# A change to a kernel

A Trainium2 kernel in raw Bass. Each change is traced through the code before it is run; then its result is given, and at the end why.

## The inputs

The reference program's inputs, by name, type and shape:

~~~text
L0_attn_a_x: float32 [16, 256, 128]
L0_attn_a_ln1_g: float32 [2, 128]
L0_attn_a_ln1_b: float32 [2, 128]
L0_attn_a_wq: float32 [2, 128, 1024]
L0_attn_a_wk: float32 [2, 128, 1024]
L0_attn_a_wv: float32 [2, 128, 1024]
L0_attn_a_mem_k: float32 [2, 16, 32, 64]
L0_attn_a_mem_v: float32 [2, 16, 32, 64]
L0_attn_a_pre_proj: float32 [2, 16, 16]
L0_attn_a_post_proj: float32 [2, 16, 16]
L0_attn_a_wo: float32 [2, 1024, 128]
L0_attn_a_bo: float32 [2, 128]
L0_attn_a_ln2_g: float32 [2, 128]
L0_attn_a_ln2_b: float32 [2, 128]
L0_attn_a_w1: float32 [2, 128, 512]
L0_attn_a_b1: float32 [2, 512]
L0_attn_a_w2: float32 [2, 512, 128]
L0_attn_a_b2: float32 [2, 128]
L0_attn_b_Wq: float32 [128, 128]
L0_attn_b_Wk: float32 [128, 128]
L0_attn_b_Wv: float32 [128, 128]
L0_attn_b_Wo: float32 [128, 128]
L0_attn_b_Wg: float32 [128, 128]
L0_attn_b_bg: float32 [128]
L0_ffn_router_w: float32 [8, 128]
L0_ffn_w1: float32 [8, 128, 512]
L0_ffn_b1: float32 [8, 512]
L0_ffn_w2: float32 [8, 512, 128]
L0_ffn_b2: float32 [8, 128]
~~~

## The kernel

This version passes the check below. Parts that the changes do not touch are left out, as marked.

~~~python
from contextlib import ExitStack
import concourse.bass as bass
from concourse import mybir
ALU = mybir.AluOpType
ACT = mybir.ActivationFunctionType
F32 = mybir.dt.float32
P = 128
B, T, D = 16, 256, 128
TT = T // P
H, DH, MKV, TOPK = 16, 64, 32, 64
DEPTH = 2
NC_H = H * DH // P
J = MKV + T
FC = 4 * D // P
ROWS = P // H
TILES = T // ROWS
HALF = TILES // TT
PAIR = 4
STEPS = 2 * PAIR
WI = [MKV + P, J]
EPS = 1e-5
MASKED = -(2.0 ** 126)
TAKEN = -3.0e38
DR, XS, ES = 4, 6, 4
def width(t):
    return ROWS * (t + 1) + MKV
def key_chunks(w):
    return [(j, min(P, w - j)) for j in range(0, w, P)]
class Turns:
    def __init__(self, names, banks):
        self.at = {name: n for n, name in enumerate(names)}
        self.banks = banks
    def bank(self, name):
        return self.at[name] % self.banks
    def full(self, name):
        return self.at[name] // self.banks + 1
    def free(self, name):
        return self.at[name] // self.banks
def wait(eng, sem, value):
    if value > 0:
        eng.wait_ge(sem, value)
def side_plan():
    plan = {t: [] for t in range(TILES)}
    for n in range(4):
        plan[2 + n].append(("av1", n))
    for h in range(H):
        plan[6 + h // 4].append(("dots1", h))
    plan[9].append(("wo1", 0))
    plan[12].append(("turn_ff", 0))
    plan[14] += [("up", 0), ("up", 1)]
    plan[16].append(("down", 0))
    for n in range(4):
        plan[18 + n].append(("av0", n))
    plan[22].append(("wo0", 0))
    plan[22].append(("turn_qkv", 0))
    for c in range(NC_H):
        plan[24 + c // 4].append(("qk", c))
    for h in range(H):
        plan[26 + h // 8].append(("dots0", h))
    for n in range(6):
        plan[28 + n // 2].append(("v", n))
    return plan
ADD_WO1, BRING, ADD_DOWN, STATS_QKV, KMEM, ADD_WO0 = 12, 14, 18, 20, 22, 24
PLAN = side_plan()
FIRST_JOBS = [("turn_qkv", 0)] + [("qk", c) for c in range(NC_H)] + [("dots0", h) for h in range(H)] \
    + [("v", n) for n in range(6)]
LAST_JOBS = [("av1", n) for n in range(4)] + [("wo1", 0), ("turn_ff", 0), ("up", 0), ("up", 1), ("down", 0)]
SIDE_BANKS = 4
def takes_bank(job):
    return not (job[0] in ("av0", "av1") and job[1] % 2)
def side_turns(jobs_of_steps):
    return Turns([(s,) + job for s, jobs in jobs_of_steps for job in jobs if takes_bank(job)], SIDE_BANKS)
def program(nc, a, out):
    with ExitStack() as ctx:
        def sb(name, shape, where=None):
            return (where or ctx).enter_context(nc.sbuf_tensor(name, shape, F32))
        def sem(name):
            return ctx.enter_context(nc.semaphore(name))
        x = sb("x", [P, B + 2, TT * D])
        ident = sb("ident", [P, P])
        minus_half = sb("minus_half", [P, TT])
        ones = sb("ones", [1, P])
        mv = sb("mv", [P, 2, TT, 2])
        bst = sb("bst", [P, TT, 6])
        rstd = sb("rstd", [P, 2, TT])
        shift = sb("shift", [P, 2, TT])
        vare = sb("vare", [P, TT])
        s_load = sem("s_load")
        s_set = sem("s_set")
        s_diag = sem("s_diag")
        s_out = sem("s_out")
        s_tail = sem("s_tail")
        s_mask = sem("s_mask")
        banks = [ctx.enter_context(nc.psum_tensor(f"bank{i}", [P, 512], F32)) for i in range(8)]
        attention(nc, a, x, ident, minus_half, ones, mv, bst, rstd, shift, vare, banks, s_load, s_set, s_diag)
        tail(nc, a, x, ident, minus_half, mv, bst, rstd, vare, banks, s_tail, s_mask)
        with nc.Block() as block:
            @block.sync
            def _(sp):
                sp.dma_start(out.rearrange("b (t p) d -> p b t d", p=P),
                             x[:, 1:B + 1, :].rearrange("p b (t d) -> p b t d", t=TT)).then_inc(s_out, 16)
                sp.wait_ge(s_out, 16)
def attention(nc, a, x, ident, minus_half, ones, mv, bst, rstd, shift, vare, banks, s_load, s_set, s_diag):
    with ExitStack() as ctx:
        def sb(name, shape):
            return ctx.enter_context(nc.sbuf_tensor(name, shape, F32))
        sems = []
        def sem(name):
            s = ctx.enter_context(nc.semaphore(name))
            sems.append(s)
            return s
        wq = sb("wq", [P, DEPTH, H * DH])
        wk = sb("wk", [P, DEPTH, H * DH])
        wv = sb("wv", [P, DEPTH, H * DH])
        wo = sb("wo", [P, DEPTH, NC_H, D])
        w1 = sb("w1", [P, DEPTH, FC * P])
        w2 = sb("w2", [P, DEPTH, FC, D])
        gains = sb("gains", [P, 4, DEPTH])
        b1 = sb("b1", [P, DEPTH, FC])
        bo = sb("bo", [1, DEPTH, D])
        b2 = sb("b2", [1, DEPTH, D])
        pre = sb("pre", [P, DEPTH, P])
        post = sb("post", [P, DEPTH, H * ROWS])
        own = sb("own", [P, ROWS])
        stack = sb("stack", [P, 2, DEPTH, H])
        causal = sb("causal", [P, ROWS])
        z = sb("z", [P, 2, TT * D])
        xh = sb("xh", [P, TT * D])
        xnT = sb("xnT", [P, MKV + T])
        qT = sb("qT", [P, NC_H, T])
        kmem = sb("kmem", [P, DEPTH, NC_H, MKV])
        kT = sb("kT", [P, NC_H, J])
        v = sb("v", [P, 2, 3, H * DH])
        dots = [sb(f"dots{i}", [P, H, WI[i]]) for i in range(TT)]
        gathered = sb("gathered", [P, DR, J])
        mixed = sb("mixed", [P, XS, J])
        left = sb("left", [P, 2, J])
        top = sb("top", [P, XS, TOPK])
        nmax = sb("nmax", [P, XS])
        e = sb("e", [P, ES, J])
        total = sb("total", [P, 2])
        rtotal = sb("rtotal", [P, 2])
        spost = sb("spost", [P, 2, H * ROWS])
        pT = [[sb(f"pT{i}{c}", [n, H, P]) for c, (_, n) in enumerate(key_chunks(WI[i]))] for i in range(TT)]
        oT = sb("oT", [P, NC_H, P])
        gT = sb("gT", [P, FC, T])
        mix_bank, post_bank, side_bank = banks[0:2], banks[2:4], banks[4:8]
        with nc.Block() as block:
            @block.sync
            def _(sp):
                loads = [
                    (x[:, 1:3, :].rearrange("p b (t d) -> p b t d", t=TT),
                     a["x"][0:2].rearrange("b (t p) d -> p b t d", p=P)),
                    (x[:, 3:B + 1, :].rearrange("p b (t d) -> p b t d", t=TT),
                     a["x"][2:B].rearrange("b (t p) d -> p b t d", p=P)),
                    (wq[:, :, :], a["wq"].rearrange("l p n -> p l n")),
                    (wk[:, :, :], a["wk"].rearrange("l p n -> p l n")),
                    (wv[:, :, :], a["wv"].rearrange("l p n -> p l n")),
                    (gains[:, :, :], a["gains"]),
                    (b1[:, :, :], a["b1"]),
                    (bo[:, :, :], a["bo"][None, :, :]),
                    (b2[:, :, :], a["b2"][None, :, :]),
                ]
                for l in range(DEPTH):
                    loads.append((wo[:, l, :, :], a["wo"][l].rearrange("(c p) n -> p c n", p=P)))
                    loads.append((w2[:, l, :, :], a["w2"][l].rearrange("(c p) n -> p c n", p=P)))
                    loads.append((w1[:, l, :], a["w1"][l]))
                    for hh in range(2):
                        loads.append((kmem[hh * DH:(hh + 1) * DH, l, :, :],
                                      a["mem_kT"][l].rearrange("(c hh) d m -> hh d c m", hh=2)[hh]))
                for to, source in loads:
                    sp.dma_start(to, source).then_inc(s_load, 16)
                for n, name in enumerate(("pre", "post")):
                    for i in range(ROWS):
                        sp.dma_start(stack[i * H:(i + 1) * H, n, :, :], a[name].rearrange("l h k -> h l k")) \
                          .then_inc(s_diag, 16)
                sp.wait_ge(s_load, 16 * len(loads))
                sp.wait_ge(s_diag, 16 * 2 * ROWS)
            @block.gpsimd
            def _(pool):
                pool.memset(ident[:, :], 0.0).then_inc(s_set, 1)
                pool.memset(own[:, :], 1.0).then_inc(s_set, 1)
                pool.memset(causal[:, :], 0.0).then_inc(s_set, 1)
                pool.memset(ones[:, :], 1.0).then_inc(s_set, 1)
                pool.memset(minus_half[:, :], -0.5).then_inc(s_set, 1)
                pool.wait_ge(s_set, 3)
                pool.affine_select(out=ident[:, :], in_=ident[:, :], compare_op=ALU.not_equal, fill=1.0, base=0,
                                   pattern=[[-1, P]], channel_multiplier=1).then_inc(s_set, 1)
                pool.affine_select(out=causal[:, :], in_=causal[:, :], compare_op=ALU.is_ge, fill=MASKED, base=0,
                                   pattern=[[-H, ROWS]], channel_multiplier=1).then_inc(s_set, 1)
                pool.affine_select(out=own[:, :], in_=own[:, :], compare_op=ALU.is_ge, fill=0.0, base=0,
                                   pattern=[[-H, ROWS]], channel_multiplier=1).then_inc(s_set, 1)
                pool.wait_ge(s_set, 8)
                pool.affine_select(out=own[:, :], in_=own[:, :], compare_op=ALU.is_ge, fill=0.0, base=H - 1,
                                   pattern=[[H, ROWS]], channel_multiplier=-1).then_inc(s_set, 1)
            @block.vector
            def _(dve):
                for buf in (z[:, :, :], xnT[:, 0:MKV], x[:, 0, :], x[:, B + 1, :], v[:, :, :, :]):
                    dve.memset(buf, 0.0)
                for half in pT:
                    for chunk in half:
                        dve.memset(chunk[:, :, :], 0.0)
                dve.wait_ge(s_set, 9)
                dve.wait_ge(s_diag, 16 * 2 * ROWS)
                for l in range(DEPTH):
                    dve.tensor_tensor(pre[:, l, :].rearrange("p (i k) -> p i k", i=ROWS),
                                      stack[:, 0, l, None, :].broadcast_to([P, ROWS, H]),
                                      own[:, :, None].broadcast_to([P, ROWS, H]), ALU.mult)
                    dve.tensor_tensor(post[:, l, :].rearrange("p (k i) -> p k i", i=ROWS),
                                      stack[:, 1, l, :, None].broadcast_to([P, H, ROWS]),
                                      own[:, None, :].broadcast_to([P, H, ROWS]), ALU.mult)
        s_gath = [sem(f"s_gath{i}") for i in range(DR)]
        s_vmem = sem("s_vmem")
        s_kmem = sem("s_kmem")
        s_mix = sem("s_mix")
        s_x = sem("s_x")
        s_masked = sem("s_masked")
        s_max = sem("s_max")
        s_dve = sem("s_dve")
        s_nmax = sem("s_nmax")
        s_e = sem("s_e")
        s_r = sem("s_r")
        s_spost = sem("s_spost")
        s_post = sem("s_post")
        s_p = sem("s_p")
        s_full = [sem(f"s_full{i}") for i in range(SIDE_BANKS)]
        s_free = [sem(f"s_free{i}") for i in range(SIDE_BANKS)]
        s_xin = sem("s_xin")
        s_stats = sem("s_stats")
        s_pool = sem("s_pool")
        s_norm = sem("s_norm")
        def run(jobs_of_steps, ln_order, tiles, x_done, x_new):
            turns = Turns([(s,) + job for s, jobs in jobs_of_steps for job in jobs if takes_bank(job)], SIDE_BANKS)
            now = {s: (s % PAIR) // 2 for s, _ in jobs_of_steps}
            done = {s: ((s - 1) % PAIR) // 2 for s, _ in jobs_of_steps}
            coming = {s: ((s + 1) % PAIR) // 2 for s, _ in jobs_of_steps}
            def acquire(pe, s, job):
                b = turns.bank((s,) + job)
                wait(pe, s_free[b], turns.free((s,) + job))
                return side_bank[b], s_full[b]
            def filled(eng, s, job):
                b = turns.bank((s,) + job)
                eng.wait_ge(s_full[b], turns.full((s,) + job))
                return side_bank[b], s_free[b]
            def emptied(eng, s, job):
                if (s,) + job in turns.at:
                    eng.wait_ge(s_free[turns.bank((s,) + job)], turns.full((s,) + job))
            def vmems(s):
                return sum(1 for r, jobs in jobs_of_steps if ("v", 5) in jobs and r <= s)
            kmems = vmems
            def pool_kmem(pool, s):
                if (s, "dots1", H - 1) in turns.at:
                    filled(pool, s, ("dots1", H - 1))
                pool.tensor_copy(kT[:, :, 0:MKV], kmem[:, coming[s], :, :]).then_inc(s_kmem, 1)
            def sp_vmem(sp, s):
                emptied(sp, s, ("v", 1))
                sp.dma_start(v[0:MKV, (s + 1) % 2, 0, :].rearrange("m (h d) -> m h d", h=H),
                             a["mem_v"][coming[s]].rearrange("h m d -> m h d")).then_inc(s_vmem, 16)
            def norms(s, kind):
                return ln_order.index((s, kind)) + 1
            def pe_dots(pe, s, half, h):
                bank, full = acquire(pe, s, (f"dots{half}", h))
                if h == 0:
                    emptied(pe, s if half == 0 else s - 1, ("qk", NC_H - 1))
                    wait(pe, s_kmem, kmems(s if half == 0 else s - 1))
                lo = DH * (h % 2)
                nc.tensor.matmul(bank[:, 0:WI[half]], qT[lo:lo + DH, h // 2, half * P:(half + 1) * P],
                                 kT[lo:lo + DH, h // 2, 0:WI[half]], start=True, stop=True).then_inc(full, 1)
            def pe_av(pe, s, half, n, stream):
# ... lines 270 to 272 left out
                if n == 0 and tiles:
                    wait(pe, s_p, TILES * s + (HALF if half == 0 else 0))
                if n == 0 and half == 0:
                    emptied(pe, s - 1, ("v", 5))
# ... lines 277 to 288 left out
            def pe_wo(pe, s, half, layer):
                bank, full = acquire(pe, s, (f"wo{half}", 0))
                emptied(pe, s, (f"av{half}", 2))
                for c in range(NC_H):
                    nc.tensor.matmul(bank[:, 0:D], oT[:, c, :], wo[:, layer, c, :], start=(c == 0), stop=False)
                nc.tensor.matmul(bank[:, 0:D], ones[0:1, :], bo[0:1, layer, :], start=False, stop=True) \
                    .then_inc(full, 1)
            def pe_turn(pe, s, name, kind):
                bank, full = acquire(pe, s, (name, 0))
                pe.wait_ge(s_norm, norms(s, kind))
                for t in range(TT):
                    last = nc.tensor.transpose(bank[:, t * P:(t + 1) * P], xh[:, t * D:(t + 1) * D], ident[:, :])
                last.then_inc(full, 1)
            def pe_up(pe, s, n, layer):
                bank, full = acquire(pe, s, ("up", n))
                emptied(pe, s, ("turn_ff", 0))
                for c in range(2):
                    f = (2 * n + c) * P
                    last = nc.tensor.matmul(bank[:, c * T:(c + 1) * T], w1[:, layer, f:f + P], xnT[:, MKV:J],
                                            start=True, stop=True)
                last.then_inc(full, 1)
            def pe_down(pe, s, layer):
                bank, full = acquire(pe, s, ("down", 0))
                emptied(pe, s, ("up", 1))
                for t in range(TT):
                    for c in range(FC):
                        nc.tensor.matmul(bank[:, t * D:(t + 1) * D], gT[:, c, t * P:(t + 1) * P], w2[:, layer, c, :],
                                         start=(c == 0), stop=False)
                    last = nc.tensor.matmul(bank[:, t * D:(t + 1) * D], ones[0:1, :], b2[0:1, layer, :],
                                            start=False, stop=True)
                last.then_inc(full, 1)
            def pe_qk(pe, s, c, layer):
                bank, full = acquire(pe, s, ("qk", c))
                emptied(pe, s, ("turn_qkv", 0))
                nc.tensor.matmul(bank[:, 0:T], wq[:, layer, c * P:(c + 1) * P], xnT[:, MKV:J], start=True, stop=True)
                nc.tensor.matmul(bank[:, T:2 * T], wk[:, layer, c * P:(c + 1) * P], xnT[:, MKV:J],
                                 start=True, stop=True).then_inc(full, 1)
            def pe_v(pe, s, n, layer):
                r, cols = n // 2, slice((n % 2) * 512, (n % 2 + 1) * 512)
                m = min(P, J - r * P)
                bank, full = acquire(pe, s, ("v", n))
                nc.tensor.matmul(bank[0:m, :], xnT[:, r * P:r * P + m], wv[:, layer, cols],
                                 start=True, stop=True).then_inc(full, 1)
            def pe_side(pe, s, name, n):
                if name == "dots1":
                    pe_dots(pe, s, 1, n)
                elif name == "dots0":
                    pe_dots(pe, s, 0, n)
                elif name == "av1":
                    pe_av(pe, s, 1, n, (s - 1) % 2)
                elif name == "av0":
                    pe_av(pe, s, 0, n, s % 2)
                elif name == "wo1":
# ... lines 342 to 356 left out
            def pe_mix(pe, n):
                w, bank = width(n % TILES), mix_bank[n % 2]
                pe.wait_ge(s_gath[n % DR], 16 * (n // DR + 1))
                wait(pe, s_x, n - 1)
                nc.tensor.matmul(bank[:, 0:w], pre[:, now[n // TILES], :], gathered[:, n % DR, 0:w],
                                 start=True, stop=True).then_inc(s_mix, 1)
            def pe_post(pe, n):
                pe.wait_ge(s_spost, n + 1)
                wait(pe, s_p, n - 1)
                for k, (j, m) in enumerate(key_chunks(width(n % TILES))):
                    last = nc.tensor.matmul(post_bank[n % 2][0:m, k * P:(k + 1) * P], e[:, n % ES, j:j + m],
                                            spost[:, n % 2, :], start=True, stop=True)
                last.then_inc(s_post, 1)
            def act_side(act, s, name, n):
                if name in ("wo0", "wo1", "down") or not takes_bank((name, n + 1)) and n % 2 == 0:
                    return
                if name in ("av0", "av1"):
                    bank, free = filled(act, s, (name, n - 1))
                    act.copy(oT[:, 2 * (n - 1):2 * (n - 1) + 4, :].rearrange("p c i -> p (c i)"), bank[:, :]) \
                       .then_inc(free, 1)
                    return
                bank, free = filled(act, s, (name, n))
                if name in ("dots0", "dots1"):
                    half = int(name[4])
                    act.copy(dots[half][:, n, :], bank[:, 0:WI[half]]).then_inc(free, 1)
                elif name in ("turn_ff", "turn_qkv"):
                    row, layer = (2, done[s]) if name == "turn_ff" else (0, coming[s])
                    act.activation(xnT[:, MKV:J], bank[:, 0:T], ACT.Identity, bias=gains[:, row + 1, layer:layer + 1],
                                   scale=gains[:, row, layer:layer + 1]).then_inc(free, 1)
                elif name == "up":
                    for c in range(2):
                        f = 2 * n + c
                        last = act.activation(gT[:, f, :], bank[:, c * T:(c + 1) * T], ACT.Gelu,
                                              bias=b1[:, done[s], f:f + 1])
                    last.then_inc(free, 1)
                elif name == "qk":
                    act.mul(qT[:, n, :], bank[:, 0:T], float(DH) ** -0.5)
                    act.copy(kT[:, n, MKV:J], bank[:, T:2 * T]).then_inc(free, 1)
                elif name == "v":
                    r, m = n // 2, min(P, J - n // 2 * P)
                    act.copy(v[0:m, (s + 1) % 2, r, (n % 2) * 512:(n % 2 + 1) * 512], bank[0:m, :]).then_inc(free, 1)
            def act_copy(act, n):
                w = width(n % TILES)
                act.wait_ge(s_mix, n + 1)
                wait(act, s_r, n + 1 - XS)
                act.copy(mixed[:, n % XS, 0:w], mix_bank[n % 2][:, 0:w]).then_inc(s_x, 1)
            def act_exp(act, n):
                w = width(n % TILES)
                act.wait_ge(s_nmax, n + 1)
                if w <= TOPK:
                    wait(act, s_r, n - 1)
                    act.activation(e[:, n % ES, 0:w], mixed[:, n % XS, 0:w], ACT.Exp, bias=nmax[:, n % XS:n % XS + 1],
                                   accum_out=total[:, n % 2:n % 2 + 1]).then_inc(s_e, 1)
                else:
                    act.activation(e[:, n % ES, 0:w], mixed[:, n % XS, 0:w], ACT.Exp,
                                   bias=nmax[:, n % XS:n % XS + 1]).then_inc(s_e, 1)
            def act_probs(act, n):
                t = n % TILES
                half, at = t // HALF, ROWS * (t % HALF)
                act.wait_ge(s_post, n + 1)
                for k, (j, m) in enumerate(key_chunks(width(t))):
                    last = act.copy(pT[half][k][0:m, :, at:at + ROWS],
                                    post_bank[n % 2][0:m, k * P:(k + 1) * P].rearrange("p (h i) -> p h i", i=ROWS))
                last.then_inc(s_p, 1)
            chain = [0]
            def link(ins):
                ins.then_inc(s_dve, 1)
                chain[0] += 1
                return chain[0]
            def dve_own(dve):
                dve.wait_ge(s_dve, chain[0])
            late = []
            def dve_inverse(dve, n):
                wait(dve, s_spost, n - 1)
                dve.reciprocal(rtotal[:, n % 2:n % 2 + 1], total[:, n % 2:n % 2 + 1]).then_inc(s_r, 1)
            def dve_top(dve, tiles_at_once):
                w = {n: width(n % TILES) for n in tiles_at_once}
                at = {}
                for n in tiles_at_once:
                    dve.wait_ge(s_masked, n + 1)
                    wait(dve, s_nmax, n + 1 - XS)
                    dve.max(top[:, n % XS, 0:8], mixed[:, n % XS, 0:w[n]]).then_inc(s_max, 1)
                while late:
                    n = late.pop(0)
                    dve.wait_ge(s_e, n + 1)
                    dve_inverse(dve, n)
                picky = [n for n in tiles_at_once if w[n] > TOPK]
                for r in range(8, TOPK, 8):
                    for n in picky:
                        if r == 8:
                            dve.wait_ge(s_max, n + 1)
                        else:
                            dve.wait_ge(s_dve, at[n])
                        source = mixed[:, n % XS, 0:w[n]] if r == 8 else left[:, n % 2, 0:w[n]]
                        at[n] = link(dve.match_replace(left[:, n % 2, 0:w[n]], top[:, n % XS, r - 8:r], source, TAKEN))
                    for n in picky:
                        dve.wait_ge(s_dve, at[n])
                        at[n] = link(dve.max(top[:, n % XS, r:r + 8], left[:, n % 2, 0:w[n]]))
                for n in picky:
                    dve.wait_ge(s_e, n + 1)
                    dve.wait_ge(s_dve, at[n])
                    at[n] = link(dve.scalar_tensor_tensor(
                        out=e[:, n % ES, 0:w[n]], in0=mixed[:, n % XS, 0:w[n]], scalar=top[:, n % XS, TOPK - 1:TOPK],
                        in1=e[:, n % ES, 0:w[n]], op0=ALU.is_ge, op1=ALU.mult, accum_out=total[:, n % 2:n % 2 + 1]))
                for n in tiles_at_once:
                    if n in picky:
                        dve.wait_ge(s_dve, at[n])
                        dve_inverse(dve, n)
                    else:
                        late.append(n)
            def dve_stats(dve, s, kind, source):
                k = norms(s, kind) - 1
                for t in range(TT):
                    link(dve.bn_stats(bst[:, t, :], source[:, t * D:(t + 1) * D]))
                dve_own(dve)
                for t in range(TT):
                    last = dve.bn_aggr(mv[:, k % 2, t, :], bst[:, t, :])
                last.then_inc(s_stats, 1)
                dve.wait_ge(s_stats, k + 1)
            def dve_wo(dve, s, half, stream):
                bank, free = filled(dve, s, (f"wo{half}", 0))
                part = z[:, stream, half * D:(half + 1) * D]
                dve.tensor_tensor(part, part, bank[:, 0:D], ALU.add).then_inc(free, 1)
            def dve_down(dve, s):
                stream = (s - 1) % 2
                bank, free = filled(dve, s, ("down", 0))
                dve.tensor_tensor(z[:, stream, :], z[:, stream, :], bank[:, 0:TT * D], ALU.add).then_inc(free, 1)
                if done[s] == DEPTH - 1:
                    emptied(dve, s, ("down", 0))
                    here = x[:, bass.ds(x_done(s), 1), :]
                    link(dve.tensor_tensor(here, here, z[:, stream:stream + 1, :], ALU.add))
            pooled = [0]
            def pool_link(pool, ins):
                ins.then_inc(s_pool, 1)
                pooled[0] += 1
                pool.wait_ge(s_pool, pooled[0])
            def pool_bring(pool, s):
                if (s, "turn_ff", 0) in turns.at:
                    filled(pool, s, ("turn_ff", 0))
                pool.tensor_copy(xh[:, None, :], x[:, bass.ds(x_new(s), 1), :]).then_inc(s_xin, 1)
            def pool_norm(pool, s, kind, source, to):
                k = norms(s, kind) - 1
                m = mv[:, k % 2, :, :]
                before = {"ff": (s - 1, "turn_qkv", 0), "qkv": (s, "turn_ff", 0)}.get(kind)
                if before in turns.at:
                    filled(pool, before[0], before[1:])
                pool.wait_ge(s_stats, k + 1)
                pool_link(pool, pool.tensor_scalar(vare[:, :], m[:, :, 1], 1.0, EPS, ALU.mult, ALU.add))
                pool_link(pool, pool.tensor_tensor(rstd[:, k % 2, :], vare[:, :], minus_half[:, :], ALU.pow))
                pool_link(pool, pool.tensor_tensor(shift[:, k % 2, :], m[:, :, 0], rstd[:, k % 2, :], ALU.mult))
                for t in range(TT):
                    last = pool.tensor_scalar(to[:, t * D:(t + 1) * D], source[:, t * D:(t + 1) * D],
                                              rstd[:, k % 2, t:t + 1], shift[:, k % 2, t:t + 1], ALU.mult, ALU.subtract)
                last.then_inc(s_norm, 1)
                pool.wait_ge(s_norm, k + 1)
            def pool_nmax(pool, n):
                pool.wait_ge(s_max, n + 1)
                wait(pool, s_e, n + 1 - XS)
                pool.tensor_scalar(nmax[:, n % XS:n % XS + 1], top[:, n % XS, 0:1], -1.0, 1.0, ALU.mult, ALU.mult) \
                    .then_inc(s_nmax, 1)
            def pool_mask(pool, n):
                w = width(n % TILES)
                pool.wait_ge(s_x, n + 1)
                edge = mixed[:, n % XS, w - ROWS:w]
                pool.tensor_tensor(edge, edge, causal[:, :], ALU.add).then_inc(s_masked, 1)
            def pool_spost(pool, n):
                pool.wait_ge(s_r, n + 1)
                wait(pool, s_post, n - 1)
                pool.tensor_scalar(spost[:, n % 2, :], post[:, now[n // TILES], :], rtotal[:, n % 2:n % 2 + 1], 1.0,
                                   ALU.mult, ALU.mult).then_inc(s_spost, 1)
            with nc.Block() as block:
                @block.sync
                def _(sp):
                    if not tiles and ("v", 1) in jobs_of_steps[0][1]:
                        sp_vmem(sp, jobs_of_steps[0][0])
                    for n in range(tiles):
                        s, t = n // TILES, n % TILES
                        if t == 0:
                            emptied(sp, s - 1, ("dots0", H - 1))
                        if t == HALF:
                            emptied(sp, s, ("dots1", H - 1))
                        wait(sp, s_mix, n + 1 - DR)
                        i = ROWS * (t % HALF)
                        if t == 4 and s > 0:
                            sp_vmem(sp, s - 1)
                        sp.dma_start(gathered[:, n % DR, 0:width(t)],
                                     dots[t // HALF][i:i + ROWS, :, 0:width(t)]).then_inc(s_gath[n % DR], 16)
                    if tiles:
                        sp_vmem(sp, STEPS - 1)
                    wait(sp, s_vmem, 16 * vmems(STEPS))
                @block.tensor
                def _(pe):
                    if not tiles:
                        for s, jobs in jobs_of_steps:
                            for name, k in jobs:
                                pe_side(pe, s, name, k)
                        return
                    for n in range(4):
                        pe_mix(pe, n)
                    for n in range(0, tiles, 2):
                        if n:
                            pe_post(pe, n - 2)
                            pe_post(pe, n - 1)
                        if n + 4 < tiles:
                            pe_mix(pe, n + 4)
                            pe_mix(pe, n + 5)
                        for name, k in PLAN[n % TILES] + PLAN[n % TILES + 1]:
                            pe_side(pe, n // TILES, name, k)
                    pe_post(pe, tiles - 2)
                    pe_post(pe, tiles - 1)
                @block.scalar
                def _(act):
                    if not tiles:
                        for s, jobs in jobs_of_steps:
                            for name, k in jobs:
                                act_side(act, s, name, k)
                        return
                    for n in range(4):
                        act_copy(act, n)
                    for n in range(0, tiles, 2):
                        act_exp(act, n)
                        act_exp(act, n + 1)
                        if n:
                            act_probs(act, n - 2)
                            act_probs(act, n - 1)
                        if n + 4 < tiles:
                            act_copy(act, n + 4)
                            act_copy(act, n + 5)
                        for name, k in PLAN[n % TILES] + PLAN[n % TILES + 1]:
                            act_side(act, n // TILES, name, k)
                    act_probs(act, tiles - 2)
                    act_probs(act, tiles - 1)
                def dve_finish(dve, s, at=None):
                    if at in (None, ADD_WO1):
                        dve_wo(dve, s, 1, (s - 1) % 2)
                        emptied(dve, s, ("wo1", 0))
                        dve_stats(dve, s, "ff", z[:, (s - 1) % 2, :])
                    if at in (None, ADD_DOWN):
                        dve_down(dve, s)
                def dve_prepare(dve, s, at=None):
                    if at in (None, ADD_DOWN) and (s, "new") in ln_order:
                        dve.wait_ge(s_xin, sum(1 for r, kind in ln_order if kind == "new" and r <= s))
                        dve_stats(dve, s, "new", xh)
                    if at in (None, STATS_QKV):
                        if (s, "new") in ln_order:
                            dve.wait_ge(s_norm, norms(s, "new"))
                        dve_stats(dve, s, "qkv", z[:, (s + 1) % 2, :])
                @block.vector
                def _(dve):
                    for s, jobs in jobs_of_steps:
                        if not tiles:
                            if ("wo1", 0) in jobs:
                                dve_finish(dve, s)
                            else:
                                dve_prepare(dve, s)
                            continue
                        for t in range(0, TILES, 2):
                            dve_finish(dve, s, t)
                            dve_prepare(dve, s, t)
                            if t == ADD_WO0:
                                dve_wo(dve, s, 0, s % 2)
                            dve_top(dve, (TILES * s + t, TILES * s + t + 1))
                def pool_finish(pool, s, at=None):
                    if at in (None, ADD_WO1):
                        pool_norm(pool, s, "ff", z[:, (s - 1) % 2, :], xh)
                def pool_prepare(pool, s, at=None):
                    if (s, "new") in ln_order:
                        if at in (None, BRING):
                            pool_bring(pool, s)
                        if at in (None, ADD_DOWN):
                            pool_norm(pool, s, "new", xh, z[:, (s + 1) % 2, :])
                    if at in (None, STATS_QKV):
                        pool_norm(pool, s, "qkv", z[:, (s + 1) % 2, :], xh)
                    if at in (None, KMEM):
                        pool_kmem(pool, s)
                @block.gpsimd
                def _(pool):
                    if tiles:
                        for n in range(4):
                            pool_mask(pool, n)
                    for s, jobs in jobs_of_steps:
                        if not tiles:
                            if ("wo1", 0) in jobs:
                                pool_finish(pool, s)
                            else:
                                pool_prepare(pool, s)
                            continue
                        for t in range(0, TILES, 2):
                            n = TILES * s + t
                            if n:
                                pool_spost(pool, n - 2)
                                pool_spost(pool, n - 1)
                            pool_nmax(pool, n)
                            pool_nmax(pool, n + 1)
                            if n + 4 < tiles:
                                pool_mask(pool, n + 4)
                                pool_mask(pool, n + 5)
                            pool_finish(pool, s, t)
                            pool_prepare(pool, s, t)
                    if tiles:
                        pool_spost(pool, tiles - 2)
                        pool_spost(pool, tiles - 1)
            for used in sems:
                nc.sync.sem_clear(used)
            nc.all_engine_barrier(sem_only=True)
        run([(-1, FIRST_JOBS)], [(-1, "new"), (-1, "qkv")], 0, None, lambda s: 1)
        step_jobs = [job for t in range(TILES) for job in PLAN[t]]
        order = [(first + s, kind) for first in range(0, STEPS, PAIR)
                 for s, kind in ((0, "ff"), (0, "new"), (0, "qkv"), (1, "ff"), (1, "qkv"), (2, "ff"), (2, "qkv"),
                                 (3, "ff"), (3, "new"), (3, "qkv"))]
        with nc.Fori(0, B * PAIR // (2 * STEPS)) as turn:
            def slot(s):
                return turn * (2 * STEPS // PAIR) + (2 * (s // PAIR) + {0: 0, 3: 1}[s % PAIR])
            run([(s, step_jobs) for s in range(STEPS)], order, TILES * STEPS, slot, lambda s: slot(s) + 2)
        run([(STEPS, LAST_JOBS)], [(STEPS, "ff")], 0, lambda s: B, None)
EXPERTS, HIDDEN = 8, 512
CAPACITY = int(T * 2.0 / EXPERTS) + 1
HC = HIDDEN // P
GROUP = 8
LH, LD = 16, D // 16
LGROUP = 8
ROWG = 4
PAD = ROWG * LD + LD
LEPS = 1e-6
class Tail:
    def __init__(self, nc, ctx, x, ident, minus_half, mv, bst, rstd, vare):
        self.nc, self.x, self.ident, self.minus_half = nc, x, ident, minus_half
        self.mv, self.bst, self.rstd, self.vare = mv, bst, rstd, vare
        self.xh = ctx.enter_context(nc.sbuf_tensor("xh2", [P, 2, TT * D], F32))
        self.xnT = ctx.enter_context(nc.sbuf_tensor("xnT2", [P, 2, T], F32))
        names = ("s_agg", "s_stat", "s_vare", "s_rstd", "s_tok", "s_turned", "s_xnT")
        self.sems = [ctx.enter_context(nc.semaphore(name)) for name in names]
        self.agg, self.stat, self.var, self.rs, self.tok, self.turned, self.done = self.sems
    def dve_stats(self, dve, i, slot):
        wait(dve, self.stat, i)
        for t in range(TT):
            last = dve.bn_stats(self.bst[:, t, :], self.x[:, bass.ds(slot, 1), t * D:(t + 1) * D]
                                .rearrange("p o d -> p (o d)"))
        last.then_inc(self.agg, 1)
        dve.wait_ge(self.agg, i + 1)
        wait(dve, self.rs, i - 1)
        for t in range(TT):
            last = dve.bn_aggr(self.mv[:, i % 2, t, :], self.bst[:, t, :])
        last.then_inc(self.stat, 1)
    def pool_rstd(self, pool, i):
        pool.wait_ge(self.stat, i + 1)
        pool.tensor_scalar(self.vare[:, :], self.mv[:, i % 2, :, 1], 1.0, EPS, ALU.mult, ALU.add) \
            .then_inc(self.var, 1)
        pool.wait_ge(self.var, i + 1)
        wait(pool, self.tok, i - 1)
        pool.tensor_tensor(self.rstd[:, i % 2, :], self.vare[:, :], self.minus_half[:, :], ALU.pow) \
            .then_inc(self.rs, 1)
        pool.wait_ge(self.rs, i + 1)
    def dve_norm(self, dve, i, slot):
        dve.wait_ge(self.rs, i + 1)
        dve.wait_ge(self.stat, i + 1)
        wait(dve, self.turned, i - 1)
        for t in range(TT):
            last = dve.tensor_scalar(self.xh[:, i % 2, t * D:(t + 1) * D],
                                     self.x[:, bass.ds(slot, 1), t * D:(t + 1) * D].rearrange("p o d -> p (o d)"),
                                     self.mv[:, i % 2, t, 0:1], self.rstd[:, i % 2, t:t + 1],
                                     ALU.subtract, ALU.mult)
        last.then_inc(self.tok, 1)
    def pe_turn(self, pe, i, bank):
        pe.wait_ge(self.tok, i + 1)
        wait(pe, self.done, i - 1)
        for t in range(TT):
            last = pe.transpose(bank[:, t * P:(t + 1) * P], self.xh[:, i % 2, t * D:(t + 1) * D], self.ident[:, :])
        last.then_inc(self.turned, 1)
    def act_turn(self, act, i, bank, readers):
        act.wait_ge(self.turned, i + 1)
        for s, per in readers:
            wait(act, s, per * (i - 1))
        act.copy(self.xnT[:, i % 2, :], bank[:, 0:T]).then_inc(self.done, 1)
def clear(nc, sems):
    for used in sems:
        nc.sync.sem_clear(used)
    nc.all_engine_barrier(sem_only=True)
class Experts:
    def __init__(self, nc, a, ctx):
        def sb(name, shape):
            return ctx.enter_context(nc.sbuf_tensor(name, shape, F32))
        self.router = sb("router", [P, EXPERTS])
        self.w1 = sb("ew1", [P, EXPERTS, HIDDEN])
        self.w2 = sb("ew2", [P, EXPERTS, HC, D])
        self.b1 = sb("eb1", [P, EXPERTS, HC])
        self.b2 = sb("eb2", [EXPERTS, D])
        self.loads = [(self.router[:, :], a["router"]), (self.b1[:, :, :], a["eb1"]), (self.b2[:, :], a["eb2"])]
        for n in range(EXPERTS):
            self.loads.append((self.w1[:, n, :], a["ew1"][n]))
            self.loads.append((self.w2[:, n, :, :], a["ew2"][n].rearrange("(c p) n -> p c n", p=P)))
        self.xall = sb("xall", [P, B, T])
        self.score = sb("score", [P, TT, B, EXPERTS])
        self.one = sb("one_each", [P, TT, B])
        self.inv = sb("inv_each", [P, TT, B])
        self.turned = sb("sturn", [P, T])
        self.left = sb("sleft", [P, T])
        self.top = sb("stop", [P, -(-CAPACITY // 8) * 8])
        self.above = sb("above", [P, T])
        self.equal = sb("equal", [P, T])
        self.run_of = sb("run_of", [P, T])
        self.unit = sb("unit", [P, T])
        self.count = sb("count", [P, 1])
        self.room = sb("room", [P, 1])
        self.gate = sb("gate", [P, TT, B, EXPERTS])
        self.g = sb("g", [P, 2, TT, EXPERTS])
        self.gT = sb("gT8", [EXPERTS, 2, T])
        self.xs = sb("xs", [P, 2, T])
        self.hT = sb("hT", [P, 2, HC, T])
        self.acc = sb("eacc", [P, 2, TT * D])
        names = ("s_logit", "s_score", "s_xall", "s_link", "s_exp", "s_pe", "s_act", "s_g", "s_gt", "s_gT", "s_bias",
                 "s_init", "s_xs", "s_up", "s_h", "s_down", "s_acc", "s_unit")
        self.sem = {name: ctx.enter_context(nc.semaphore("e" + name)) for name in names}
    def route(self, nc, f, banks):
        s = self.sem
        turn_bank, logit_bank = banks[0:2], banks[2:4]
        with nc.Fori(0, B // GROUP) as group:
            with nc.Block() as block:
                def pool_keep(pool, i):
                    pool.wait_ge(f.done, i + 1)
                    pool.tensor_copy(self.xall[:, bass.ds(group * GROUP + i, 1), :], f.xnT[:, i % 2, None, :]) \
                        .then_inc(s["s_xall"], 1)
                @block.vector
                def _(dve):
                    f.dve_stats(dve, 0, group * GROUP + 1)
                    for i in range(GROUP):
                        if i + 1 < GROUP:
                            f.dve_stats(dve, i + 1, group * GROUP + i + 2)
                        f.dve_norm(dve, i, group * GROUP + i + 1)
                @block.gpsimd
                def _(pool):
                    for i in range(GROUP):
                        f.pool_rstd(pool, i)
                        if i:
                            pool_keep(pool, i - 1)
                    pool_keep(pool, GROUP - 1)
                @block.tensor
                def _(pe):
                    f.pe_turn(pe, 0, turn_bank[0])
                    for i in range(GROUP):
                        if i + 1 < GROUP:
                            f.pe_turn(pe, i + 1, turn_bank[(i + 1) % 2])
                        pe.wait_ge(f.done, i + 1)
                        wait(pe, s["s_score"], i - 1)
                        for t in range(TT):
                            last = pe.matmul(logit_bank[i % 2][:, t * EXPERTS:(t + 1) * EXPERTS],
                                             f.xnT[:, i % 2, t * P:(t + 1) * P], self.router[:, :],
                                             start=True, stop=True)
                        last.then_inc(s["s_logit"], 1)
                @block.scalar
                def _(act):
                    for i in range(GROUP):
                        f.act_turn(act, i, turn_bank[i % 2], [(s["s_logit"], 1), (s["s_xall"], 1)])
                        act.wait_ge(s["s_logit"], i + 1)
                        act.copy(self.score[:, :, bass.ds(group * GROUP + i, 1), :],
                                 logit_bank[i % 2][:, 0:TT * EXPERTS]
                                 .rearrange("p (t o e) -> p t o e", t=TT, o=1)).then_inc(s["s_score"], 1)
# ... lines 814 to 824 left out
                def link(ins):
                    ins.then_inc(s["s_link"], 1)
                    count[0] += 1
                    dve.wait_ge(s["s_link"], count[0])
# ... lines 829 to 857 left out
            def _(act):
                act.wait_ge(s["s_unit"], 1)
                act.activation(score, score, ACT.Exp).then_inc(s["s_exp"], 1)
                act.wait_ge(s["s_pe"], 1)
                act.copy(self.turned[:, :], banks[0][:, 0:T]).then_inc(s["s_act"], 1)
                act.wait_ge(s["s_pe"], 2)
                act.copy(self.gate[:, :, :, :].rearrange("p t b e -> p (t b e)"), banks[1][:, 0:T]) \
                   .then_inc(s["s_act"], 1)
            @block.tensor
            def _(pe):
                pe.wait_ge(s["s_unit"], 2)
                for t in range(TT):
                    last = pe.transpose(banks[0][:, t * P:(t + 1) * P],
                                        self.score[:, t, :, :].rearrange("p b e -> p (b e)"), f.ident[:, :])
                last.then_inc(s["s_pe"], 1)
                pe.wait_ge(s["s_unit"], 3)
                for t in range(TT):
                    last = pe.transpose(banks[1][:, t * P:(t + 1) * P], self.turned[:, t * P:(t + 1) * P],
                                        f.ident[:, :])
                last.then_inc(s["s_pe"], 1)
# ... lines 878 to 908 left out
            def pe_up(pe, k):
                i, n = k // EXPERTS, k % EXPERTS
                if n == 0:
                    pe.wait_ge(s["s_xs"], i + 1)
                for half in range(2):
                    wait(pe, s["s_h"], 2 * k + half - 3)
                    for c in range(2):
                        h = (2 * half + c) * P
                        last = pe.matmul(up_bank[(2 * k + half) % 4][:, c * T:(c + 1) * T],
                                         self.w1[:, n, h:h + P], self.xs[:, i % 2, :], start=True, stop=True)
                    last.then_inc(s["s_up"], 1)
            with nc.Block() as block:
                @block.gpsimd
                def _(pool):
                    for i in range(GROUP):
                        wait(pool, s["s_up"], 2 * EXPERTS * (i - 1))
                        pool.tensor_copy(self.xs[:, i % 2, None, :], self.xall[:, bass.ds(group * GROUP + i, 1), :]) \
                            .then_inc(s["s_xs"], 1)
# ... lines 927 to 986 left out
    def run(self, nc, f, banks):
        self.route(nc, f, banks)
        self.choose(nc, f, banks)
        self.mix(nc, f, banks)
class Linear:
    def __init__(self, nc, a, ctx):
        def sb(name, shape):
            return ctx.enter_context(nc.sbuf_tensor(name, shape, F32))
        self.wT = sb("lwT", [P, 5, D])
        self.nbg = sb("nbg", [P, 1])
        self.loads = [(self.wT[:, n, :], a[name]) for n, name in enumerate(("lq", "lk", "lg", "lv", "lo"))]
        self.loads.append((self.nbg[:, :], a["lbg"]))
        self.head = sb("lhead", [P, LH])
        self.fourth = sb("lfourth", [P, ROWG])
# ... lines 1001 to 1016 left out
        self.sem = {name: ctx.enter_context(nc.semaphore("l" + name)) for name in names}
    @staticmethod
    def own_columns(padded):
        return padded.rearrange("p (m k) -> p m k", k=PAD)[:, :, 0:LD]
# ... lines 1021 to 1027 left out
                def slot(i):
                    return group * LGROUP + i + 1
# ... lines 1030 to 1083 left out
                def pe_out(pe, i):
                    pe.wait_ge(s["s_out"], i + 1)
                    wait(pe, s["s_x"], i)
                    for t in range(TT):
                        last = pe.matmul(y_bank[:, t * D:(t + 1) * D], self.oT[:, i % 2, t * P:(t + 1) * P],
                                         self.wT[:, 4, :], start=True, stop=True)
                    last.then_inc(s["s_y"], 1)
# ... lines 1091 to 1124 left out
                def act_keys(act, i):
                    act.wait_ge(s["s_kt"], i + 1)
                    act.copy(self.kf[:, i % 2, :], misc[:, 0:P]).then_inc(s["s_kf"], 1)
                @block.scalar
                def _(act):
                    act_project(act, 0)
                    act_project(act, 1)
                    act_keys(act, 0)
                    for i in range(LGROUP):
                        if i + 2 < LGROUP:
                            act_project(act, i + 2)
                        if i + 1 < LGROUP:
                            act_keys(act, i + 1)
                def pool_heads(pool, i):
                    pool.wait_ge(s["s_qf"], i + 1)
                    wait(pool, s["s_sc"], per * (i - 1))
                    for m in range(ROWG):
                        last = pool.tensor_scalar(self.qx[:, i % 2, m, :], self.qf[:, i % 3, :],
                                                  self.fourth[:, m:m + 1], 1.0, ALU.mult, ALU.mult)
                    last.then_inc(s["s_qx"], 1)
                @block.gpsimd
                def _(pool):
                    f.pool_rstd(pool, 0)
                    f.pool_rstd(pool, 1)
                    pool_heads(pool, 0)
                    for i in range(2, LGROUP + 1):
                        if i < LGROUP:
                            f.pool_rstd(pool, i)
                        pool_heads(pool, i - 1)
                linked = [0]
                def own(dve, ins):
                    ins.then_inc(s["s_link"], 1)
                    linked[0] += 1
                    dve.wait_ge(s["s_link"], linked[0])
# ... lines 1159 to 1190 left out
                def dve_out(dve, i):
                    dve.wait_ge(s["s_o"], i + 1)
                    wait(dve, s["s_out"], i)
                    own(dve, dve.tensor_scalar(self.den[:, :], nd_bank[:, T:2 * T], LEPS, None, ALU.add))
                    own(dve, dve.reciprocal(self.den[:, :], self.den[:, :]))
                    wait(dve, s["s_y"], i - 1)
                    dve.tensor_tensor(self.oT[:, i % 2, :], nd_bank[:, 0:T], self.den[:, :], ALU.mult) \
                       .then_inc(s["s_out"], 1)
                def dve_add(dve, i):
                    dve.wait_ge(s["s_y"], i + 1)
                    here = f.x[:, bass.ds(slot(i), 1), :]
                    dve.tensor_tensor(here, here, y_bank[:, None, 0:TT * D], ALU.add).then_inc(s["s_x"], 1)
                def dve_tokens(dve, i):
                    f.dve_stats(dve, i, slot(i))
                    f.dve_norm(dve, i, slot(i))
# ... lines 1206 to 1235 left out
            def _(sp):
                for to, source in loads:
                    sp.dma_start(to, source).then_inc(s_tail, 16)
                sp.wait_ge(s_tail, 16 * len(loads))
# ... lines 1240 to 1257 left out
            def _(dve):
                dve.wait_ge(s_mask, 9)
                dve.tensor_reduce(linear.fourth[:, :],
                                  linear.head[:, :].rearrange("p (r m) -> p m r", m=ROWG), mybir.AxisListType.X,
                                  ALU.add)
                dve.wait_ge(s_tail, 16 * len(loads))
                dve.tensor_scalar(linear.nbg[:, :], linear.nbg[:, :], -1.0, None, ALU.mult)
# ... lines 1265 to 1267 left out
def kernel(**inputs):
# ... lines 1269 to 1290 left out
    for name, value in laid.items():
        arrays[f"in_{name}"] = value
        args[name] = nc.dram_tensor(f"in_{name}", value.shape, _mybir.dt.from_np(value.dtype), kind="ExternalInput").ap()
    out = nc.dram_tensor("out", (B, T, D), _mybir.dt.float32, kind="ExternalOutput").ap()
# ... lines 1295 to 1297 left out
~~~

## The check

Each version is built for the chip and then run in the instruction-level simulator with its race detector on. The run must end, and the outputs must be finite and agree with the reference within bounds. A version can fail by a data race, a semaphore race, a deadlock, NaN or inf, wrong values, a read of memory that it has not written, or a refusal by the build. The simulator fills memory that was never written with NaN and refuses most reads of bytes that still belong to an earlier tile.

## Change 1, to the kernel above

~~~diff
--- before.py
+++ after.py
@@ -39,10 +39,10 @@
 def wait(eng, sem, value):
     if value > 0:
         eng.wait_ge(sem, value)
-def side_plan():
+def side_plan(av_delay):
     plan = {t: [] for t in range(TILES)}
     for n in range(4):
-        plan[2 + n].append(("av1", n))
+        plan[2 + n // 2 * 2 + av_delay].append(("av1", n))
     for h in range(H):
         plan[6 + h // 4].append(("dots1", h))
     plan[9].append(("wo1", 0))
@@ -50,7 +50,7 @@
     plan[14] += [("up", 0), ("up", 1)]
     plan[16].append(("down", 0))
     for n in range(4):
-        plan[18 + n].append(("av0", n))
+        plan[18 + n // 2 * 2 + av_delay].append(("av0", n))
     plan[22].append(("wo0", 0))
     plan[22].append(("turn_qkv", 0))
     for c in range(NC_H):
@@ -61,7 +61,8 @@
         plan[28 + n // 2].append(("v", n))
     return plan
 ADD_WO1, BRING, ADD_DOWN, STATS_QKV, KMEM, ADD_WO0 = 12, 14, 18, 20, 22, 24
-PLAN = side_plan()
+PLAN = side_plan(0)
+ACT_PLAN = side_plan(2)
 FIRST_JOBS = [("turn_qkv", 0)] + [("qk", c) for c in range(NC_H)] + [("dots0", h) for h in range(H)] \
     + [("v", n) for n in range(6)]
 LAST_JOBS = [("av1", n) for n in range(4)] + [("wo1", 0), ("turn_ff", 0), ("up", 0), ("up", 1), ("down", 0)]
@@ -582,7 +583,7 @@
                         if n + 4 < tiles:
                             act_copy(act, n + 4)
                             act_copy(act, n + 5)
-                        for name, k in PLAN[n % TILES] + PLAN[n % TILES + 1]:
+                        for name, k in ACT_PLAN[n % TILES] + ACT_PLAN[n % TILES + 1]:
                             act_side(act, n // TILES, name, k)
                     act_probs(act, tiles - 2)
                     act_probs(act, tiles - 1)
~~~

### Trace

1. The diff, in order.
 - `side_plan(av_delay)` gains a parameter. The four `av1` jobs go to `2 + n // 2 * 2 + av_delay`.
 - The four `av0` jobs go to `18 + n // 2 * 2 + av_delay`.
 - `PLAN = side_plan(0)`, and a new `ACT_PLAN = side_plan(2)`.
 - The scalar loop iterates `ACT_PLAN`. Touched: when ACT copies side banks into `oT` and increments `s_free`. No shape, buffer or semaphore is new.

2. PE order. Old keys for `av1`: 2, 3, 4, 5. New: n=0,1 at 2; n=2,3 at 4. The loop joins `PLAN[n % TILES] + PLAN[n % TILES + 1]`, so trip 2 still gives av1 0,1 and trip 4 gives av1 2,3. For `av0`, trip 18 gives 0,1 and trip 20 gives 2,3, as before. `step_jobs` flattens to the same sequence, so every bank and count in `Turns` is unchanged.

3. ACT order. Keys: av1 0,1 at 4; 2,3 at 6; av0 0,1 at 20; 2,3 at 22. Does a shared key reverse an order? At 6 the av appends run before `("dots1", h)`, giving av1 2, av1 3, dots1 0..3. At 22 the av appends precede `("wo0", 0)` and `("turn_qkv", 0)`. The largest key is 22, below 32, so no KeyError. ACT's job sequence matches PE's.

4. Copies. `act_side` returns for av n=0 and 2; n=1 waits on bank (av,0) and copies chunks 0..3 of `oT`; n=3 waits on (av,2) and copies 4..7. Each pair shares a trip, so the early return loses nothing.

5. Bank cycle at trip 6? Per step, av1 0 is turn i, av1 2 is i+1, dots1 0 and 1 are i+2 and i+3, dots1 2 needs bank i, and dots1 3 needs bank i+1. PE at trip 6 first issues posts 4,5 and mixes 10,11, then stops at dots1 3 until ACT's trip 6 copies av1 3. ACT before that needs `s_nmax` 7 and 8, `s_post` 6, `s_mix` 12. PE's posts and mixes precede the stalled dots; Pool's nmax 6,7 needs DVE maxima of masks made at trip 2. No return edge; it closes.

6. Trip 22: PE `pe_wo` calls `emptied(pe, s, ("av0", 2))`, now met only in ACT's trip 22. ACT first needs nmax 22,23, posts 20,21, and mixes 26,27. PE issued the latter two before wo0. Post 21 needs spost 21, hence `s_r` 22, from DVE trip 20 (width 208, a picky tile). `act_copy(27)` needs `s_r` 22 as well. Could DVE be stuck on wo0? `dve_wo` for half 0 is at `ADD_WO0` = 24, after top(22,23). Pool's `pool_kmem` at 22 follows nmax and waits only on dots1 15, filled at trip 8. Norm qkv at Pool trip 20 needs stats from DVE trip 20. No cycle.

7. wo1 is PE trip 8 and waits on av1 2, freed in ACT trip 6; DVE takes wo1 at trip 12. Nothing waits backwards.

8. `oT` reuse. ACT writes av0 data at trip 20 after `filled`, whose PE matmul follows wo1's matmuls. The Trainium skill states that matmuls complete in program order, so wo1 has finished reading. The next step's av1 copies are likewise behind wo0. Delay does not weaken either.

9. `pT` reuse is the less obvious place: could ACT overwrite it before its own av wait? av1 reads `pT[1]`; tile 16 is written by `act_probs` at trip 18, while ACT waits for av1's fill at trips 4 and 6. av0 reads `pT[0]`; it is next written at trip 2 of the next step, while the waits now sit at 20 and 22. Both still come first. The forward wait for av0 is `s_p >= 32s + 16`; ACT trip 16 finishes tiles 14,15 before it, and ACT waits on no av0 there.

10. `s_free` counts. Each bank's next fill waits on the previous free, so increments by ACT and DVE stay alternated by PE. Pending waits name the same values. SP's waits on dots0 15, dots1 15 and v 1 concern ACT jobs whose trips did not move.

11. Ends. At s=0, `emptied` on step -1 is empty; av1 runs from trip 2 as before. At s=7, ACT's last av copy is trip 22, inside the loop, before `sem_clear`. Prologue and epilogue use `jobs_of_steps` on both engines, unaffected. Part of `pe_av` is left out; its body is unchanged and no verdict is taken from it.

12. Weighing: the riskiest change is wo0 waiting on an ACT copy of its own trip; it closes because ACT's prerequisites in trip 22 are issued by PE before wo0 and DVE's wait for wo0 is only at 24. The `pT` rewrite closes by ACT's fill waits at 6 and 22. The forecast is a pass.

Verdict before the run: it passes the check (chance of passing: 95 in 100).

### Result

The version passed the check.

## Why change 1 passed

A near version deadlocked:

~~~text
DeadlockException: Deadlock detected!
simulate(): machine quiescent with 37 timeline(s) still parked — deadlock:
  core 0 I-1056: parked on SemWait { wait: SyncWait { sync_type: semaphore, id: 128, ant_name: Some("s_free1"), wait_mode: sem_ge_imm, wait_value: Some(1), wait_reg: None }, receive_overhead_ns: 29 }
  core 0 I-16393: parked on SemWait { wait: SyncWait { sync_type: semaphore, id: 113, ant_name: Some("s_x"), wait_mode: sem_ge_imm, wait_value: Some(13), wait_reg: None }, receive_overhead_ns: 35 }
[cut]
~~~

From that version to this one:

~~~diff
--- before.py
+++ after.py
@@ -43,5 +43,5 @@
     plan = {t: [] for t in range(TILES)}
     for n in range(4):
-        plan[2 + n + av_delay].append(("av1", n))
+        plan[2 + n // 2 * 2 + av_delay].append(("av1", n))
     for h in range(H):
         plan[6 + h // 4].append(("dots1", h))
@@ -51,5 +51,5 @@
     plan[16].append(("down", 0))
     for n in range(4):
-        plan[18 + n + av_delay].append(("av0", n))
+        plan[18 + n // 2 * 2 + av_delay].append(("av0", n))
     plan[22].append(("wo0", 0))
     plan[22].append(("turn_qkv", 0))
~~~

The change is safe because ACT still takes the side jobs in PE's order; only its av1 and av0 copies come one trip later. This rule comes from the code: four banks are handed out by turn, and PE's `acquire` waits for the previous holder's `s_free`.

The fragile place is trip 6. With `2 + n // 2 * 2 + av_delay`, ACT's av1 2 and av1 3 both have key 6. They are appended before dots1 0 to 3, so the copy that frees their bank comes first. At trip 22 the same pairing keeps av0 3 ahead of `turn_qkv`.

The near version's `2 + n + av_delay` gave key 6 to av1 2 and key 7 to av1 3, so ACT met dots1 0 to 3 before av1 3. In step 0, av1 2 holds bank 1 and dots1 3 is its next user. PE therefore waits for `s_free1` to reach 1, as the message prints, while ACT, likely, waits for dots1 3 to fill that bank.

ACT had made copies up to tile 11, so `s_x` stays at 12. The wait for 13 is likely Pool's `pool_mask` for tile 12.

A second cycle in the near version, not run, sits at trip 22. ACT would wait for `turn_qkv` before av0 3, while PE's `pe_wo` waits for av0 2's bank to be emptied before reaching `turn_qkv`.

On a chip. No chip run of this version is shown, and a pass in the simulator leaves that open.

The trace in hindsight. The forecast was right. Step 3 decided it, by listing the order within keys 6 and 22. Step 5 followed bank i+1 to dots1 3, the bank on which the near version stopped, and step 6 closed wo0's wait on the av0 copy. The pass settles in the simulator the open doubts of those steps, a return edge at trip 6 or 22. Step 11 noted that part of `pe_av` is left out, but its body is unchanged; no step rests on a guess about it.

To carry over. When one engine's job plan is delayed against another's and both share rotating banks, merge the keys of each trip and check that the two job orders still agree, especially where a job that frees a bank shares a trip with that bank's next user.
